# A change to a kernel

A Trainium2 kernel in Tile. Each change is traced through the code before it is run; then its result is given, and at the end why.

## The inputs

From the reference program:

~~~python
kernel_name = 'mk_gnn_preln_d4_gnn_r16_4f8170'
~~~

The reference program's inputs, by name, type and shape:

~~~text
x: float32 [625, 512]
src: int32 [20000]
dst: int32 [20000]
edge_attr_4: float32 [20000, 4]
edge_attr_64: float32 [20000, 64]
edge_attr_8: float32 [20000, 8]
edge_type_8: int32 [20000]
edge_weight: float32 [20000]
L0_gnn_W: float32 [512, 1024]
L0_gnn_b: float32 [512]
L1_gnn_basis0: float32 [4, 512, 512]
L1_gnn_comp0: float32 [8, 4]
L1_gnn_bias0: float32 [512]
L1_gnn_loop0: float32 [512, 512]
L1_gnn_basis1: float32 [4, 512, 512]
L1_gnn_comp1: float32 [8, 4]
L1_gnn_bias1: float32 [512]
L1_gnn_loop1: float32 [512, 512]
L2_gnn_W_up0: float32 [128, 128]
L2_gnn_W_up1: float32 [128, 128]
L2_gnn_W_mlp1: float32 [8, 64]
L2_gnn_W_mlp2: float32 [64, 64]
L2_gnn_W_mlp3: float32 [64, 64]
L2_gnn_W_mlp4: float32 [64, 512]
L2_gnn_W_out0: float32 [256, 128]
L2_gnn_W_out1: float32 [256, 128]
L3_gnn_W1: float32 [1088, 512]
L3_gnn_b1: float32 [512]
L3_gnn_W2: float32 [512, 512]
L3_gnn_b2: float32 [512]
L3_gnn_W3: float32 [1024, 512]
L3_gnn_b3: float32 [512]
L3_gnn_W4: float32 [512, 512]
L3_gnn_b4: float32 [512]
L3_gnn_gamma: float32 [512]
L3_gnn_beta: float32 [512]
~~~

## The kernel

This version passes the check below. Parts that the changes do not touch are left out, as marked.

~~~python
import math
from contextlib import ExitStack, contextmanager
import concourse.bass as bass
import concourse.tile as tile
from concourse import mybir
from concourse.masks import make_identity
from concourse._compat import with_exitstack
F32 = mybir.dt.float32
F16 = mybir.dt.float16
I32 = mybir.dt.int32
AF = mybir.ActivationFunctionType
ALU = mybir.AluOpType
N = 625
E = 20000
D = 512
P = 125
NC = N // P
NT = E // P
G = 4
NG = NT // G
GE = G * P
KD = D // 128
R = 8
NB = 4
MUL = 128
HM = MUL // 2
EPS = 1e-5
# ... lines 28 to 40 stand in the diff
        ea4 = const.tile([P, NT, 4], F32, name="ea4")
        x_all = const.tile([128, NC, D], F32, name="x")
        x = x_all[:P]
        nc.sync.dma_start(dst_i, a["dst"])
        nc.sync.dma_start(src_i, a["src"])
        nc.scalar.dma_start(ew, a["edge_weight"])
        T = 128 // R
        et_r = x_all.rearrange("p c d -> p (c d)")[:, :E // T].bitcast(I32)
        et = a["edge_type_row"]
        nc.sync.dma_start(et_r, bass.AP(
            tensor=et.tensor, offset=et.offset, ap=[[E // T, T], [0, R], [1, E // T]]))
        et_r = et_r.rearrange("p (k e) -> p k e", e=P)
        comp = const.tile([128, 2, NB], F32, name="comp")
        for l in range(2):
            cl = a[f"L1_gnn_comp{l}"]
            nc.scalar.dma_start(comp[:, l, :], bass.AP(
                tensor=cl.tensor, offset=cl.offset, ap=[[0, T], [NB, R], [1, NB]]))
        tile_i = temp.tile([P, NT], I32, name="tile_i")
        nc.gpsimd.iota(tile_i, pattern=[[1, NT]], base=0, channel_multiplier=0)
        iota_i = temp.tile([P, N], I32, name="iota_i")
        nc.gpsimd.iota(iota_i, pattern=[[1, N]], base=0, channel_multiplier=0)
        src_no = temp.tile([P, NC, 128], I32, name="src_no")
        nc.gpsimd.iota(src_no, pattern=[[P, NC], [1, 128]], base=0, channel_multiplier=0)
        row_no = const.tile([128, 1], I32, name="row_no")
        nc.gpsimd.iota(row_no, pattern=[[1, 1]], base=-64, channel_multiplier=1)
        ident = const.tile([128, 128], F32, name="ident")
        make_identity(nc, ident)
        ones = const.tile([P, 1], F32, name="ones")
        nc.vector.memset(ones, 1.0)
        eps = const.tile([P, 1], F32, name="eps")
        nc.vector.memset(eps, EPS)
        two = const.tile([128, 1], F32, name="two")
        nc.vector.memset(two, 2.0)
        tile_f = temp.tile([P, NT], F32, name="tile_f")
        nc.vector.tensor_copy(tile_f, tile_i)
        iota_f = const.tile([P, N], F32, name="iota_f")
        nc.vector.tensor_copy(iota_f, iota_i)
        iota_s = const.tile([P, NC, 128], F16, name="iota_s")
        row = const.tile([128, 1], F32, name="row")
        nc.vector.tensor_copy(row, row_no)
        blk_i = temp.tile([128, T, R], I32, name="blk_i")
        nc.gpsimd.iota(blk_i, pattern=[[-R, T], [-1, R]], base=0, channel_multiplier=1)
        rel_i = temp.tile([128, T, R], I32, name="rel_i")
        nc.gpsimd.iota(rel_i, pattern=[[0, T], [1, R]], base=0, channel_multiplier=0)
        blk = temp.tile([128, T, R], F32, name="blk")
        nc.vector.tensor_copy(blk, blk_i)
        nc.vector.tensor_scalar(blk, blk, 0.0, None, op0=ALU.is_equal)
        rel = temp.tile([128, T, R], F32, name="rel")
        nc.vector.tensor_copy(rel, rel_i)
        nc.vector.tensor_mul(rel, rel, blk)
        rel_no = const.tile([128, 1], F32, name="rel_no")
# ... lines 92 to 112 stand in the diff
        n_far = nc.values_load(far, min_val=0, max_val=E)
    with tc.If(n_far < 1) as ordered:
        gnn_body(tc, a, out, locals_of(locals()), True)
    with ordered.Else():
        gnn_body(tc, a, out, locals_of(locals()), False)
def tiles_chunks(t, near):
    if not near:
        return list(range(NC))
    lo = max(0, math.ceil(t * PACE - SLACK))
    hi = min(N - 1, math.floor((t + 1) * PACE + SLACK))
    return list(range(lo // P, hi // P + 1))
@with_exitstack
# ... lines 125 to 131 stand in the diff
    dram = ctx.enter_context(tc.tile_pool(name=f"dram{sfx}", bufs=1, space=bass.MemoryType.DRAM))
    where = [tiles_chunks(t, near) for t in range(NT)]
    first_t = [min(t for t in range(NT) if c in where[t]) for c in range(NC)]
    last_t = [max(t for t in range(NT) if c in where[t]) for c in range(NC)]
    pools = {}
    @contextmanager
    def banks(name, n_ps):
        with tc.tile_pool(name=f"ps_{name}{sfx}", bufs=n_ps, space=bass.MemoryType.PSUM) as p, \
                tc.tile_pool(name=f"acc_{name}{sfx}", bufs=1, space=bass.MemoryType.PSUM) as q:
            pools.update(ps=p, acc=q)
            yield
    def ps(name):
        return pools["ps"].tile([128, 512], F32, tag="ps", name=name)
    def accs(name):
        return [pools["acc"].tile([P, D], F32, tag=f"acc{c}", name=f"{name}{c}") for c in range(NC)]
    def chunks(v):
        return v.rearrange("(c p) d -> p c d", p=128)
    def bcast(v, n, parts=P):
        return bass.AP(tensor=v.tensor, offset=v.offset, ap=[[0, parts], [1, n]])
    hT = node.tile([128, KD, N], F32, tag="hT", name="hT")
    ef_ap = a["edge_attr_8"]
    def load_rest():
        nc.sync.dma_start(x, a["x"].rearrange("(c p) d -> p c d", p=P))
        nc.sync.dma_start(ea4, a["edge_attr_4"])
    def norm_stats(c, keep=lambda i: i):
        stats = work.tile([P, 6], F32, tag="stats1", name="stats1", bufs=NC)
        mv = work.tile([P, 2], F32, tag="mv1", name="mv1", bufs=NC)
        rstd = work.tile([P, 1], F32, tag="rstd1", name="rstd1", bufs=NC)
        keep(nc.vector.bn_stats(stats, x[:, c, :]))
        keep(nc.vector.bn_aggr(mv, stats))
        nc.scalar.activation(rstd, mv[:, 1:2], AF.Sqrt, bias=eps)
        return mv, rstd
    def norm_relu(h, c, stats, keep=lambda i: i):
        mv, rstd = stats
        off = work.tile([P, 1], F32, tag="off1", name="off1", bufs=NC)
        keep(nc.vector.reciprocal(rstd, rstd))
        keep(nc.vector.scalar_tensor_tensor(off, mv[:, 0:1], -1.0, rstd, op0=ALU.mult, op1=ALU.mult))
        nc.scalar.activation(h[:, c, :], x[:, c, :], AF.Relu, bias=off, scale=rstd)
# ... lines 170 to 174 left out
    def transposed(dst, v, c):
        t = ps("tr")
        for k in range(KD):
            nc.tensor.transpose(t[:, k * P:(k + 1) * P], v[:, k * 128:(k + 1) * 128], ident[:P, :P])
        nc.scalar.copy(dst[:, :, c * P:(c + 1) * P],
                       t[:, :KD * P].rearrange("p (k n) -> p k n", k=KD))
    def one_hot(t, weighted=False):
        o = work.tile([P, N], F32, tag="oh", name="oh", bufs=4)
# ... lines 183 to 185 left out
        if weighted:
            nc.vector.tensor_scalar(o, iota_f[:, cols], dst_f[:, t:t + 1], ew[:, t:t + 1],
                                    op0=ALU.is_equal, op1=ALU.mult)
        else:
            nc.vector.tensor_scalar(o, iota_f[:, cols], dst_f[:, t:t + 1], None, op0=ALU.is_equal)
        return o
    def gather(table, idx, t, dst, **kw):
        return nc.gpsimd.indirect_dma_start(
            out=dst, out_offset=None, in_=table,
            in_offset=bass.IndirectOffsetOnAxis(ap=idx[:, t:t + 1], axis=0), **kw)
# ... lines 196 to 199 left out
    def mish(pool, dst, z, parts, cols):
        def tmp(name):
            return pool.tile([128, 512], F32, tag=name, name=name)[:parts, :cols]
# ... lines 203 to 205 left out
        nc.vector.scalar_tensor_tensor(n, u, 2.0, u, op0=ALU.add, op1=ALU.mult)
        nc.scalar.activation(r, n, AF.Ln, bias=two[:parts])
        nc.scalar.activation(r, r, AF.Exp, scale=-1.0)
        nc.vector.scalar_tensor_tensor(e, n, 2.0, r, op0=ALU.add, op1=ALU.mult)
        nc.gpsimd.tensor_mul(q, n, r)
        nc.vector.scalar_tensor_tensor(q, e, 2.0, q, op0=ALU.subtract, op1=ALU.mult)
        nc.vector.scalar_tensor_tensor(dst, q, -1.0, z, op0=ALU.mult, op1=ALU.mult)
    def store_x():
        nc.sync.dma_start(out.rearrange("(c p) d -> p c d", p=P), x)
    def layer0(wts):
        with tc.tile_pool(name="layer0", bufs=2) as lp:
            wbig = wts.tile([128, 16, D], F32, tag="big", name="w0", bufs=2)
            nc.sync.dma_start(wbig[:, :8, :], chunks(a["L0_gnn_W"]))
            b0 = lp.tile([P, D], F32, name="b0", bufs=1)
            nc.sync.dma_start(b0, bcast(a["L0_gnn_b"], D))
# ... lines 221 to 223 left out
            REST = N - 512
            cnt = accs("cnt")
            rest0, rest1 = ps("rest0"), ps("rest1")
            for t in range(NT):
                os_ = lp.tile([P, N], F16, tag="ohs", name="ohs", bufs=4)
                od = lp.tile([P, N], F16, tag="ohd", name="ohd", bufs=4)
                nc.vector.tensor_scalar(os_, iota_h, src_f[:, t:t + 1], None, op0=ALU.is_equal)
                nc.vector.tensor_scalar(od, iota_h, dst_f[:, t:t + 1], None, op0=ALU.is_equal)
                first, last = t == 0, t == NT - 1
                for c in range(NC):
                    w = os_[:, c * P:(c + 1) * P]
                    nc.tensor.matmul(cnt[c], w, od[:, :512], start=first, stop=last)
# ... lines 236 to 240 left out
            cm = lp.tile([P, NC, N], F32, name="cm", bufs=1)
            for c in range(NC):
                nc.scalar.copy(cm[:, c, :512], cnt[c])
# ... lines 244 to 246 left out
            for c in range(NC):
                for s in range(NC):
                    nc.tensor.matmul(pc[:P, c:c + 1], cm[:, s, c * P:(c + 1) * P], ones,
# ... lines 250 to 253 left out
            mT = lp.tile([128, KD, N], F32, tag="mT", name="mT", bufs=1)
            for c in range(NC):
# ... lines 256 to 262 left out
                nc.vector.tensor_add(x[:, c, :], x[:, c, :], b0)
# ... lines 264 to 270 left out
    def layer1(wts):
        with tc.tile_pool(name="layer1", bufs=2) as lp:
            def relational(l, final):
# ... lines 274 to 277 left out
                comp = lp.tile([128, R * NB], F32, tag="comp", name="comp")
                nc.sync.dma_start(comp, bcast(a[f"L1_gnn_comp{l}"], R * NB, 128))
                bias = lp.tile([P, D], F32, tag="bias1", name="bias1")
                nc.sync.dma_start(bias, bcast(a[f"L1_gnn_bias{l}"], D))
                table = dram.tile([R * N, D], F32, tag=f"rel{l}", name=f"rel{l}")
                for r in range(R):
                    wr = lp.tile([128, KD * D], F32, tag="wr", name="wr")
                    for b in range(NB):
                        bb = basis[:, b * KD:(b + 1) * KD, :].rearrange("p k d -> p (k d)")
                        co = comp[:, r * NB + b:r * NB + b + 1]
                        if b == 0:
                            nc.vector.tensor_scalar_mul(wr, bb, co)
                        else:
                            nc.vector.scalar_tensor_tensor(wr, bb, co, wr, op0=ALU.mult, op1=ALU.add)
                    st = lp.tile([P, NC, D], F32, tag="st", name="st")
                    for c in range(NC):
                        p = ps("rel")
                        for k in range(KD):
                            nc.tensor.matmul(p[:P, :], hT[:, k, c * P:(c + 1) * P], wr[:, k * D:(k + 1) * D],
                                             start=k == 0, stop=k == KD - 1)
                        nc.scalar.copy(st[:, c, :], p[:P, :])
                    nc.sync.dma_start(table[r * N:(r + 1) * N, :].rearrange("(c p) d -> p c d", p=P), st)
                acc = accs(f"agg{l}")
                for c in range(NC):
                    for k in range(KD):
                        nc.tensor.matmul(acc[c], hT[:, k, c * P:(c + 1) * P], loop[:, k, :],
                                         start=k == 0, stop=False)
                for t in range(NT):
                    m = lp.tile([P, D], F32, tag="gath", name="gath", bufs=8)
                    gather(table, row_i, t, m)
                    scatter(acc, t, one_hot(t, weighted=True), m, seeded=True)
                for c in range(NC):
                    if final:
                        nc.vector.tensor_add(x[:, c, :], x[:, c, :], bias)
                        nc.vector.tensor_add(x[:, c, :], acc[c], x[:, c, :])
                    else:
                        nc.vector.tensor_add(h[:, c, :], acc[c], bias)
                        nc.vector.tensor_scalar_max(h[:, c, :], h[:, c, :], 0.0)
                        transposed(hT, h[:, c, :], c)
            h = pre_norm()
            for c in range(NC):
                transposed(hT, h[:, c, :], c)
            relational(0, False)
# ... lines 321 to 334 stand in the diff
                    K = NT // T
# ... lines 336 to 342 stand in the diff
                    ew_k = ew.rearrange("p (t k) -> p k t", k=K)
                    keep = tc.keep_in_program_order
# ... lines 345 to 356 stand in the diff
                            q0 = i * NQ + (i > 0)
                            v = by_k[:, ks, :, q0:q0 + NQ]
# ... lines 359 to 404 stand in the diff
                        if s == NS // 2:
                            h = node.tile([P, NC, D], F32, tag="h", name="h")
                            stats = [norm_stats(c, keep) for c in range(NC)]
                        if s == NS // 2 + 1:
                            for c in range(NC):
                                norm_relu(h, c, stats[c], keep)
                with tc.tile_pool(name="layer0n", bufs=2) as lp, banks("z", 8):
                    w0 = [lp.tile([128, KD, D], F32, name=f"w0{i}", bufs=1) for i in range(2)]
                    for i in range(2):
                        nc.sync.dma_start(w0[i], chunks(a["L0_gnn_W"][i * D:(i + 1) * D, :]))
                    b0 = lp.tile([P, D], F32, name="b0", bufs=1)
                    nc.sync.dma_start(b0, bcast(a["L0_gnn_b"], D))
                    for c in range(NC):
                        transposed(hT, h[:, c, :], c)
                        nc.vector.tensor_add(x[:, c, :], x[:, c, :], b0)
                    pc = ps("pc")
                    for c in range(NC):
                        for s in range(NC):
                            nc.tensor.matmul(pc[:P, c:c + 1], cnt[:, s, c * P:(c + 1) * P], ones,
                                             start=s == 0, stop=s == NC - 1)
                    rc = lp.tile([P, NC], F32, tag="rc", name="rc")
                    nc.vector.tensor_scalar_max(rc, pc[:P, :NC], 1.0)
                    nc.vector.reciprocal(rc, rc)
                    sT = lp.tile([128, KD, N], F32, name="sT", bufs=1)
                    for f in range(KD):
                        for n0, n1 in ((0, 512), (512, N)):
                            p = ps("nsum")
                            for s in range(NC):
                                nc.tensor.matmul(p[:, :n1 - n0], h[:, s, f * 128:(f + 1) * 128],
                                                 cnt[:, s, n0:n1], start=s == 0, stop=s == NC - 1)
                            nc.scalar.copy(sT[:, f, n0:n1], p[:, :n1 - n0])
                    for c in range(NC):
                        for i, v in enumerate((hT, sT)):
                            p = ps("l0")
                            for k in range(KD):
                                nc.tensor.matmul(p[:P, :], v[:, k, c * P:(c + 1) * P], w0[i][:, k, :],
# ... lines 441 to 443 left out
                            else:
                                nc.vector.scalar_tensor_tensor(x[:, c, :], p[:P, :], rc[:, c:c + 1], x[:, c, :],
                                                               op0=ALU.mult, op1=ALU.add)
            with tc.tile_pool(name="layer1n", bufs=1) as lp, banks("y", 3):
# ... lines 448 to 450 left out
                for l in range(2):
# ... lines 452 to 467 left out
                    for s in range(NC + 1):
                        if s < NC:
                            hbs[s] = lp.tile([P, NB, D], F32, tag="hb", name="hb", bufs=2)
                            for b in range(NB):
# ... lines 472 to 477 left out
                                else:
                                    nc.scalar.copy(hbs[s][:, b, :], p[:P, :])
                        if s > 0:
                            hb = hbs.pop(s - 1)
                            if l == 1 and s == NC:
                                h = node.tile([P, NC, D], F32, tag="h", name="h")
                                tab = dram.tile([N, D], F32, tag="up", name="up")
                            for c in range(NC):
                                for b in range(NB):
                                    nc.tensor.matmul(acc[c], adj[:, s - 1, l * NB + b, c * P:(c + 1) * P],
# ... lines 488 to 499 left out
    def layer2():
        with tc.tile_pool(name="layer2", bufs=2) as lp:
# ... lines 502 to 522 left out
            s4 = SILU_2MOM / math.sqrt(64.0)
            nc.vector.tensor_scalar_mul(w4[:, :, :3, :], w4[:, :, :3, :], s4)
            nc.vector.tensor_scalar_mul(w4[:, :, 3, :], w4[:, :, 3, :], s4 / math.sqrt(3.0))
            h = pre_norm()
            tabs = [dram.tile([N, 4 * HM], F32, tag=f"up{hf}", name=f"up{hf}") for hf in range(2)]
            for c in range(NC):
                t = ps("tr2")
                hv = h[:, c, MUL:].rearrange("p (u m) -> p m u", m=3)
                nc.tensor.transpose(t[:, :P], h[:, c, :MUL], ident[:P, :P])
                for m in range(3):
                    nc.tensor.transpose(t[:, (1 + m) * P:(2 + m) * P], hv[:, m, :], ident[:P, :P])
                nc.scalar.copy(hT[:, :, c * P:(c + 1) * P],
# ... lines 535 to 540 left out
                nc.scalar.activation(st, p[:P, :].rearrange("p (k h u) -> p h k u", k=4, h=2), AF.Copy,
                                     scale=1.0 / math.sqrt(MUL))
# ... lines 543 to 546 left out
            def radial(g):
                ef = lp.tile([8, GE], F32, tag="ef", name="ef", bufs=3)
                nc.sync.dma_start(ef, a["edge_attr_8"][:, g * GE:(g + 1) * GE])
                v, scale = ef, 1.0 / math.sqrt(8.0)
# ... lines 551 to 560 left out
            mT = node.tile([128, KD, N], F32, tag="h", name="mT2")
            for hf in range(2):
                acc = accs(f"msg{hf}")
                for g in range(NG):
                    t0 = g * G
                    gt = lp.tile([P, G, 4, HM], F32, tag="gup", name="gup", bufs=3)
                    for j in range(G):
                        gather(tabs[hf], src_i, t0 + j, gt[:, j].rearrange("p k u -> p (k u)"))
# ... lines 569 to 573 left out
                    for i in range(G // 2):
# ... lines 575 to 581 left out
                        nc.scalar.copy(w[:, 2 * i:2 * i + 2].rearrange("p j k u -> p (j k u)"), p[:P, :])
                    y = ea4[:, t0:t0 + G, :]
                    y0 = y[:, :, 0:1, None].to_broadcast([P, G, 2, HM])
                    y1 = y[:, :, 1:4, None].to_broadcast([P, G, 3, HM])
# ... lines 586 to 591 left out
                    nc.vector.tensor_mul(msg[:, :, 1:4, 1, :],
                                         wy[:, :, 1:2, :].to_broadcast([P, G, 3, HM]), gt[:, :, 1:4, :])
                    nc.vector.tensor_mul(q, w[:, :, 1, :], gt[:, :, 0, :])
                    nc.vector.tensor_mul(msg[:, :, 1:4, 0, :],
                                         q[:, :, None, :].to_broadcast([P, G, 3, HM]), y1)
# ... lines 597 to 600 left out
                    for j in range(G):
                        t = t0 + j
# ... lines 603 to 608 left out
            so = 1.0 / (math.sqrt(2.0 * MUL) * 10.0)
            for c in range(NC):
# ... lines 611 to 615 left out
                nc.vector.scalar_tensor_tensor(x[:, c, :MUL], p[:P, :MUL], so, x[:, c, :MUL],
                                               op0=ALU.mult, op1=ALU.add)
                xv = x[:, c, MUL:].rearrange("p (v m) -> p m v", m=3)
                nc.vector.scalar_tensor_tensor(xv, p[:P, MUL:].rearrange("p (m v) -> p m v", m=3), so, xv,
                                               op0=ALU.mult, op1=ALU.add)
    def layer2_weights(pool):
# ... lines 622 to 640 left out
        s4 = SILU_2MOM / math.sqrt(64.0)
        nc.vector.tensor_scalar_mul(w4[:, :3, :], w4[:, :3, :], s4)
        nc.vector.tensor_scalar_mul(w4[:, 3, :], w4[:, 3, :], s4 / math.sqrt(3.0))
        return w_up, w1, w2, w3, w4, w_out, s4, e0
    def ef_of(s, i):
        e = s * 2 * GE + i * P
        return bass.AP(tensor=ef_ap.tensor, offset=ef_ap.offset + e, ap=[[E, 8], [2 * P, G], [1, P]])
    def table_rows(h, c, w_up, tab, bank):
# ... lines 649 to 651 left out
        nc.tensor.transpose(t[:, :P], h[:, c, :MUL], ident[:P, :P])
        for m in range(3):
            nc.tensor.transpose(t[:, (1 + m) * P:(2 + m) * P], hv[:, m, :], ident[:P, :P])
        nc.scalar.copy(hT[:, :, cs], t[:, :4 * P].rearrange("p (k n) -> p k n", k=4))
# ... lines 656 to 659 left out
        nc.scalar.activation(h[:, c, :], p[:P, :], AF.Copy, scale=1.0 / math.sqrt(MUL))
        nc.scalar.dma_start(tab[cs, :], h[:, c, :])
    def layer2_near(w2s, w1ab, wm3a, uh, h, tab, loads):
        W = 32
        NS = NT // (2 * G)
        with tc.tile_pool(name="layer2n", bufs=2) as lp, \
                tc.tile_pool(name="ps2n", bufs=1, space=bass.MemoryType.PSUM) as pp:
            def ps2(name):
                return pp.tile([128, 512], F32, tag="ps", name=name, bufs=2)
            def bank(name):
                return pp.tile([128, 512], F32, tag="tpw", name=name, bufs=4)
            w_up, w1, w2, w3, w4, w_out, s4, e0 = w2s
            hid = {}
            def radial(q, i):
# ... lines 674 to 685 left out
                p = [ps2("mlp") for _ in range(2)]
# ... lines 687 to 693 left out
                for r in range(2):
                    nc.scalar.activation(hid[q][r], p[r][:, :GE], AF.Silu, scale=s4 if i else 1.0 / math.sqrt(8.0))
            for c in range(NC - 2, NC):
                table_rows(h, c, w_up, tab, bank)
            mT = lp.tile([128, 8, N], F32, name="mT2", bufs=1)
            nc.gpsimd.memset(mT, 0.0)
            got, sums, ohs, msgs = {}, {}, {}, {}
            def base_of(g):
                return min(max(math.ceil(g * G * PACE - SLACK), 0), N - W)
            def rows(s):
                got[s] = []
                for j in range(2 * G):
                    got[s].append(lp.tile([P, D], F32, tag="gup", name="gup", bufs=12))
                    gather(tab, src_i, s * 2 * G + j, got[s][-1])
            def hots(s, step):
                ts = slice(s * 2 * G, (s + 1) * 2 * G)
                if step < 2:
                    if step == 0:
                        ohs[s] = (lp.tile([P, 2 * G, 4, W], F32, tag="ohy", name="ohy"),
                                  lp.tile([P, 2 * G, W], F32, tag="eq", name="eq"))
                    g = 2 * s + step
                    b = base_of(g)
                    nc.vector.tensor_tensor(ohs[s][1][:, step * G:(step + 1) * G, :],
                                            iota_f[:, None, b:b + W].to_broadcast([P, G, W]),
                                            dst_f[:, g * G:(g + 1) * G, None].to_broadcast([P, G, W]),
                                            op=ALU.is_equal)
                else:
                    oh, eq = ohs[s]
                    q = slice(2 * step - 4, 2 * step - 2)
                    nc.vector.tensor_mul(oh[:, :, q, :], eq[:, :, None, :].to_broadcast([P, 2 * G, 2, W]),
                                         ea4[:, ts, q, None].to_broadcast([P, 2 * G, 2, W]))
            def product(s, i):
                for r in range(2):
                    rws = slice(r * 64, (r + 1) * 64)
                    p = pp.tile([128, 512], F32, tag="tpw", name="tpw", bufs=4)
# ... lines 729 to 731 left out
                    g = got[s][2 * i + r].rearrange("p (k u) -> p k u", u=MUL)
                    m = lp.tile([P, 2, 4, MUL], F32, tag="msg", name="msg", bufs=7)
                    nc.vector.tensor_mul(m[:, :, 0, :], pv[:, 0:2, :],
                                         g[:, 0:1, :].to_broadcast([P, 2, MUL]))
                    nc.vector.tensor_mul(m[:, :, 1:, :], pv[:, 2:4, None, :].to_broadcast([P, 2, 3, MUL]),
                                         g[:, None, 1:, :].to_broadcast([P, 2, 3, MUL]))
                    msgs[s, 2 * i + r] = m
            def scatter2(s, i):
                g = 2 * s + i // 2
                if i % 2 == 0:
                    sums[g] = pp.tile([128, 3 * MUL], F32, tag="sum", name="sum", bufs=2)
                A = sums[g]
                for j in (2 * i, 2 * i + 1):
                    m, oh = msgs.pop((s, j)), ohs[s][0]
                    done = set()
                    def add(r, c, q, v):
                        nc.tensor.matmul(A[r * W:(r + 1) * W, c * MUL:c * MUL + v.shape[1]], oh[:, j, q, :], v,
                                         start=j % G == 0 and r not in done, stop=j % G == G - 1,
                                         skip_group_check=True, tile_position=(0, r * W))
                        done.add(r)
                    add(0, 0, 0, m[:, 0, 0:3, :].rearrange("p k u -> p (k u)"))
                    add(1, 0, 0, m[:, 0, 3, :])
                    add(2, 0, 2, m[:, 1, 0, :])
                    add(3, 0, 1, m[:, 1, 1, :])
                    add(1, 1, 1, m[:, 1, 0, :])
                    add(2, 1, 3, m[:, 1, 0, :])
                    add(3, 0, 2, m[:, 1, 2, :])
                    add(3, 0, 3, m[:, 1, 3, :])
            def evict(g):
                v = lp.tile([128, 3 * MUL], F32, tag="sv", name="sv")
                for n, c in ((128, 0), (96, 1), (32, 2)):
                    nc.scalar.copy(v[:n, c * MUL:(c + 1) * MUL], sums[g][:n, c * MUL:(c + 1) * MUL])
                sums[g] = v
            def collect(g):
# ... lines 766 to 768 left out
                for n, c in ((128, 0), (96, 1), (32, 2)):
                    nc.tensor.transpose(t[:, o:o + n], v[:n, c * MUL:(c + 1) * MUL], ident[:n, :n])
                    o += n
                b = base_of(g)
                nc.vector.tensor_add(mT[:, :, b:b + W], t[:, :o].rearrange("p (k n) -> p k n", n=W),
                                     mT[:, :, b:b + W])
            last_of = [max(g for g in range(NG) if base_of(g) < (c + 1) * P) for c in range(NC)]
            so = 1.0 / (math.sqrt(2.0 * MUL) * 10.0)
            order = ((0, 3), (5, 4), (2, 7), (6, 1))
            h3 = node.tile([P, NC, D], F32, tag="h", name="h3")
            tabs = [dram.tile([N, D], F32, tag=v, name=v) for v in ("xs", "xd")]
# ... lines 780 to 787 left out
            def nodes(c, step):
                cs = slice(c * P, (c + 1) * P)
                if step == 0:
# ... lines 791 to 795 left out
                    nc.vector.scalar_tensor_tensor(x[:, c, :MUL], p[:P, :MUL], so, x[:, c, :MUL],
                                                   op0=ALU.mult, op1=ALU.add)
                    xv = x[:, c, MUL:].rearrange("p (v m) -> p m v", m=3)
                    nc.vector.scalar_tensor_tensor(xv, p[:P, MUL:].rearrange("p (m v) -> p m v", m=3), so, xv,
                                                   op0=ALU.mult, op1=ALU.add)
# ... lines 801 to 803 left out
                elif step == 2:
                    p = bank("tr3")
                    for k in range(KD):
                        nc.tensor.transpose(p[:, k * P:(k + 1) * P], h3[:, c, k * 128:(k + 1) * 128],
                                            ident[:P, :P])
                    nc.scalar.copy(hT[:, :, cs], p[:, :KD * P].rearrange("p (k n) -> p k n", k=KD))
                else:
# ... lines 811 to 815 left out
                    nc.scalar.copy(st3[:, i, :], p[:P, :])
                    nc.scalar.dma_start(tabs[i][cs, :], st3[:, i, :])
            pairs = [(s, j) for s in range(NS) for j in range(G)]
# ... lines 819 to 822 left out
            for q in range(4):
                hots(0, q)
            LAG = 2
            for i in range(len(pairs) + LAG + 2):
                if i < len(pairs):
# ... lines 828 to 830 left out
                    if 2 <= 2 * q < NS - 2 and step in (1, 3, 5):
                        radial(q + 1, step // 2)
                    if s + 1 < NS:
                        if j == 0:
                            rows(s + 1)
                        hots(s + 1, j)
# ... lines 837 to 858 left out
    def normalized(dst, v):
# ... lines 860 to 865 left out
        nc.scalar.activation(rstd, mv[:, :, 1], AF.Sqrt, bias=eps)
        (nc.vector.reciprocal(rstd, rstd))
        for c in range(NC):
            (nc.vector.tensor_scalar(dst[:, c, :], v[:, c, :], mv[:, c, 0:1], rstd[:, c:c + 1],
                                         op0=ALU.subtract, op1=ALU.mult))
    def layer3(wts):
        with tc.tile_pool(name="layer3", bufs=2) as lp:
# ... lines 873 to 882 left out
            xs = dram.tile([N, D], F32, tag="xs", name="xs")
            xd = dram.tile([N, D], F32, tag="xd", name="xd")
            for i, tab in enumerate((xs, xd)):
                st = lp.tile([P, NC, D], F32, tag="st", name="st3", bufs=1)
                for c in range(NC):
# ... lines 888 to 891 left out
                    if i == 0:
                        nc.scalar.copy(st[:, c, :], p[:P, :])
# ... lines 894 to 901 left out
            def rows(g):
# ... lines 903 to 906 left out
                for j in range(G):
# ... lines 908 to 910 left out
                    gather(xs, src_i, t, a_s)
                    gather(xd, dst_i, t, a_d)
# ... lines 913 to 915 left out
            def first(g, f):
# ... lines 917 to 919 left out
                for j in range(G):
                    nc.tensor.matmul(p[:, j * P:(j + 1) * P], gs[j][:, f * 128:(f + 1) * 128],
                                     ident[:P, :P], start=False, stop=j == G - 1)
# ... lines 923 to 950 left out
            sent(NT - 1, m)
            mT = lp.tile([128, KD, N], F32, tag="zT", name="aT")
# ... lines 953 to 956 left out
            uT = lp.tile([128, KD, N], F32, tag="zT", name="uT")
# ... lines 958 to 979 left out
    def layer3_near(wts, wm2, own, h_tabs, uh):
        keep = tc.keep_in_program_order
        with tc.tile_pool(name="layer3n", bufs=2) as lp, banks("c", 6):
# ... lines 983 to 986 left out
            W = 32
            def base_of(g):
                return min(max(math.ceil(g * G * PACE - SLACK), 0), N - W)
            mT = node.tile([128, KD, N], F32, tag="hT", name="aT")
# ... lines 991 to 1007 left out
            dn = [dn[64:, g, :GE].bitcast(I32) for g in range(NW)]
            def rows(g):
# ... lines 1010 to 1012 left out
                if g < NW:
                    base = min(max(math.floor(g * G * PACE) - 24, 0), N - 64)
                    keep(nc.sync.dma_start(wx[g][:64, :], a["L3_gnn_W1"][2 * D:, :]))
                    keep(nc.sync.dma_start(wx[g][64:, :], xd[base:base + 64, :]))
                    keep(nc.sync.dma_start(dn[g], bcast(a["dst_row"][0, ge], GE, 64)))
                    keep(nc.vector.tensor_scalar(rt[64:, :], dn[g], float(base), row[64:, :],
                                                 op0=ALU.subtract, op1=ALU.is_equal))
# ... lines 1020 to 1022 left out
                for j in range(G):
                    gs.append(lp.tile([P, D], F32, tag="gath", name="g_s", bufs=12))
                    keep(gather(xs, src_i, g * G + j, gs[-1]))
                edges[g] = rt, gs
            def rows_added(g):
                for j in range(G):
                    keep(gather(xd, dst_i, g * G + j, edges[g][1][j], compute_op=ALU.add))
            def bounded(v, parts, cols, tag, bufs):
                u = lp.tile([128, width.get(tag, cols)], F32, tag=tag, name=tag, bufs=bufs)[:parts, :cols]
# ... lines 1032 to 1041 left out
            def times_quotient(v, e):
                n = lp.tile([128, G * D], F32, tag="um", name="n", bufs=1)[:v.shape[0], :v.shape[1]]
                keep(nc.vector.scalar_tensor_tensor(n, e, 2.0, e, op0=ALU.add, op1=ALU.mult))
# ... lines 1045 to 1050 left out
            def first(g):
                rt, gs = edges.pop(g)
                z = lp.tile([128, KD, GE], F32, tag="z", name="z", bufs=3)
                parts = ((0, 1), (2, 3)) if g == 0 else (range(G),)
                zv = flat(z).rearrange("p (a f e) -> p a f e", a=len(parts), f=KD)
                zs[g] = zv
                for n, js in enumerate(parts):
                    cols = slice(js[0] * P, (js[-1] + 1) * P)
                    ne = len(js) * P
                    pf = [ps("z1") for _ in range(KD)]
                    for f in range(KD):
                        half = slice(f % 2 * 64, f % 2 * 64 + 64) if g >= NW else slice(0, 128)
                        w = w1c if g >= NW else wx[g]
                        nc.tensor.matmul(pf[f][:, :ne], w[half, f * 128:(f + 1) * 128], rt[half, cols],
                                         start=True, stop=False)
                    for f in range(KD):
                        fs = slice(f * 128, (f + 1) * 128)
                        for i, j in enumerate(js):
                            nc.tensor.matmul(pf[f][:, i * P:(i + 1) * P], gs[j][:, fs], ident[:P, :P],
                                             start=False, stop=j == js[-1], is_transpose=True)
                        keep(nc.vector.tensor_scalar(zv[:, n, f, :], pf[f][:, :ne], b1[:, f:f + 1], None,
                                                     op0=ALU.add))
# ... lines 1073 to 1086 left out
            def sent(g):
# ... lines 1088 to 1092 left out
                base = base_of(g)
                acc[g] = pools["acc"].tile([128, 128], F32, tag="acc", name="agg3", bufs=2)
                o = work.tile([P, G, W], F32, tag="oh", name="oh")
                nc.vector.tensor_tensor(o, iota_f[:, None, base:base + W].to_broadcast([P, G, W]),
                                        dst_f[:, g * G:(g + 1) * G, None].to_broadcast([P, G, W]),
                                        op=ALU.is_equal)
                for j in range(G):
                    for i in range(KD):
                        nc.tensor.matmul(acc[g][i * W:(i + 1) * W, :], o[:, j, :],
                                         m[:, j, i * 128:(i + 1) * 128], start=j == 0, stop=j == G - 1,
                                         skip_group_check=True, tile_position=(0, i * W))
# ... lines 1104 to 1106 left out
            def collected(g):
                base = base_of(g)
                t = ps("trs")
                nc.tensor.transpose(t[:, :128], acc.pop(g), ident)
                keep(nc.vector.tensor_add(mT[:, :, base:base + W],
                                          t[:, :128].rearrange("p (f n) -> p f n", n=W),
                                          mT[:, :, base:base + W]))
# ... lines 1114 to 1125 left out
            def update_turn(c):
                u = nodes.pop(c)
                t = ps("tr")
                for k in range(KD):
                    nc.tensor.transpose(t[:, k * P:(k + 1) * P], u[:, k * 128:(k + 1) * 128], ident[:P, :P])
# ... lines 1131 to 1150 left out
            def update_root(c):
                y, mv, rstd = nodes[c]
                keep(nc.scalar.activation(rstd, mv[:, 1:2], AF.Sqrt, bias=eps))
            def update_end(c):
# ... lines 1155 to 1157 left out
                for i in range(n):
# ... lines 1159 to 1161 left out
                    keep(nc.vector.scalar_tensor_tensor(x[:, c, cols], y[:, cols], rstd, x[:, c, cols],
                                                        op0=ALU.mult, op1=ALU.add))
# ... lines 1164 to 1236 left out
    if near:
        wts2 = ctx.enter_context(tc.tile_pool(name="wts2", bufs=1))
        w2s, h2, tab2 = layers01_near(wts2)
    else:
        load_rest()
        row_i = node.tile([P, NT], I32, name="row_i")
        iota_h = node.tile([P, N], F16, name="iota_h")
        nc.vector.tensor_copy(iota_h, iota_f)
        et_i = node.tile([P, NT], I32, name="et_i")
        nc.sync.dma_start(et_i, a["edge_type_8"])
        et_f = node.tile([P, NT], F32, name="et_f")
        nc.vector.tensor_copy(et_f, et_i)
        nc.vector.scalar_tensor_tensor(row_i, et_f, float(N), src_f, op0=ALU.mult, op1=ALU.add)
        with banks("a", 3), tc.tile_pool(name="wts01", bufs=2) as wts:
            layer0(wts)
            layer1(wts)
    with tc.tile_pool(name="wts3", bufs=1) as wts:
# ... lines 1254 to 1283 left out
def kernel(**inputs):
# ... lines 1285 to 1287 left out
    def rows_first(v):
        return np.ascontiguousarray(np.swapaxes(v.reshape((NT, P) + v.shape[1:]), 0, 1))
    nc = bacc.Bacc("TRN2", target_bir_lowering=False, num_devices=1)
    arrays, args = {}, {}
    for name, v in inputs.items():
        v = np.asarray(v)
        if name in ("src", "dst", "edge_type_8", "edge_weight", "edge_attr_4"):
            v = rows_first(v)
        elif name in ("edge_attr_8", "edge_attr_64", "L0_gnn_W"):
            v = v.T
        if name == "dst":
# ... lines 1299 to 1309 left out
    out = nc.dram_tensor("out_x", (N, D), F32, kind="ExternalOutput").ap()
# ... lines 1311 to 1314 left out
~~~

## The check

Each version is built for the chip and then run in the instruction-level simulator with its race detector on. The run must end, and the outputs must be finite and agree with the reference within bounds. A version can fail by a data race, a semaphore race, a deadlock, NaN or inf, wrong values, a read of memory that it has not written, or a refusal by the build. The simulator fills memory that was never written with NaN and refuses most reads of bytes that still belong to an earlier tile. Tile gives a tile its slot at its first write; tiles of one tag take their slots in the order in which the code first writes them, while other ready work may be reordered; a deadlock over slots is found when the kernel is built.

## Change 1, to the kernel above

~~~diff
--- before.py
+++ after.py
@@ -28,13 +28,19 @@
 SILU_2MOM = 1.679177
 PACE = P * N / E
 SLACK = 8
+NS = NT // (2 * G)
+STEP = 4
+WT = 12
+WS = (2 * G - 1) * STEP + WT
 def locals_of(v):
-    return [v[k] for k in "src_i dst_i src_f dst_f ew ea4 x iota_f ident ones eps two row iota_s rel_no mine et_r comp".split()]
+    return [v[k] for k in ("src_i dst_i src_f dst_f ew ea4 x iota_f ident ones eps two row iota_s rel_no mine et_r comp rel "
+                           "base_i").split()]
 @with_exitstack
 def tile_gnn(ctx: ExitStack, tc: tile.TileContext, a: dict, out: bass.AP):
     nc = tc.nc
     const = ctx.enter_context(tc.tile_pool(name="const", bufs=1))
-    with tc.tile_pool(name="temp", bufs=1) as temp:
+    with tc.tile_pool(name="temp", bufs=1) as temp, \
+            tc.tile_pool(name="flag", bufs=1, space=bass.MemoryType.PSUM) as flag:
         src_i = const.tile([P, NT], I32, name="src_i")
         dst_i = const.tile([P, NT], I32, name="dst_i")
         ew = const.tile([P, NT], F32, name="ew")
@@ -92,21 +98,45 @@
         nc.vector.reduce_sum(rel_no, rel.rearrange("p t r -> p (t r)"), axis=mybir.AxisListType.X)
         mine = const.tile([128, T], F32, name="mine")
         nc.vector.reduce_sum(mine, blk, axis=mybir.AxisListType.X)
+        top = temp.tile([P, 128], F32, name="top")
+        nc.vector.memset(top, 0.0)
+        nc.vector.memset(top[0:1, :], 1.0)
+        step_i = temp.tile([P, NS, 2 * G], I32, name="step_i")
+        nc.gpsimd.iota(step_i, pattern=[[0, NS], [STEP, 2 * G]], base=0, channel_multiplier=0)
+        step_f = temp.tile([P, NS, 2 * G], F32, name="step_f")
+        nc.vector.tensor_copy(step_f, step_i)
+        nc.vector.tensor_scalar(step_f[:, 0, :], step_f[:, 0, :], -float(STEP), 0.0, op0=ALU.add, op1=ALU.max)
+        nc.vector.tensor_scalar(step_f[:, NS - 1, :], step_f[:, NS - 1, :], float(STEP), float(WS - WT),
+                                op0=ALU.add, op1=ALU.min)
         dst_f = const.tile([P, NT], F32, name="dst_f")
         nc.vector.tensor_copy(dst_f, dst_i)
+        by_s = dst_f.rearrange("p (s j) -> p s j", j=2 * G)
+        rel = x_all.rearrange("p c d -> p (c d)")[:P, -NT:].rearrange("p (s j) -> p s j", j=2 * G)
+        base_i = const.tile([1, NS], I32, name="base_i")
+        base_f = temp.tile([128, NS], F32, name="base_f")
+        pb = flag.tile([128, 512], F32, name="pb")
+        nc.tensor.matmul(pb[:, :NS], top, by_s[:, :, G], start=True, stop=True)
+        nc.vector.tensor_sub(rel, by_s, step_f)
         off = temp.tile([P, NT], F32, name="off")
         nc.vector.scalar_tensor_tensor(off, tile_f, -PACE, dst_f, op0=ALU.mult, op1=ALU.add)
         out_lo = temp.tile([P, NT], F32, name="out_lo")
         nc.vector.tensor_scalar(out_lo, off, -float(SLACK), None, op0=ALU.is_lt)
         nc.vector.tensor_scalar(off, off, PACE + SLACK, None, op0=ALU.is_gt)
         nc.vector.tensor_add(off, off, out_lo)
+        nc.vector.tensor_scalar(base_f, pb[:, :NS], -float(STEP * G + (WT - STEP) // 2), 0.0,
+                                op0=ALU.add, op1=ALU.max)
+        nc.vector.tensor_scalar_min(base_f, base_f, float(N - WS))
+        nc.vector.tensor_copy(base_i, base_f[:1, :])
+        nc.vector.tensor_sub(rel, rel, base_f[:P, :, None].to_broadcast([P, NS, 2 * G]))
+        flat_rel = rel.rearrange("p s j -> p (s j)")
+        nc.vector.scalar_tensor_tensor(off, flat_rel, 0.0, off, op0=ALU.is_lt, op1=ALU.add)
+        nc.vector.scalar_tensor_tensor(off, flat_rel, WT - 1.0, off, op0=ALU.is_gt, op1=ALU.add)
         n_out = const.tile([P, 1], F32, name="n_out")
         nc.vector.reduce_sum(n_out, off, axis=mybir.AxisListType.X)
         far = const.tile([1, 1], I32, name="far")
-        with tc.tile_pool(name="flag", bufs=1, space=bass.MemoryType.PSUM) as fp:
-            pf = fp.tile([128, 512], F32, name="pf")
-            nc.tensor.matmul(pf[:1, :1], n_out, ones, start=True, stop=True)
-            nc.vector.tensor_copy(far, pf[:1, :1])
+        pf = flag.tile([128, 512], F32, name="pf")
+        nc.tensor.matmul(pf[:1, :1], n_out, ones, start=True, stop=True)
+        nc.vector.tensor_copy(far, pf[:1, :1])
         src_f = const.tile([P, NT], F32, name="src_f")
         nc.vector.tensor_copy(src_f, src_i)
         nc.vector.tensor_copy(iota_s, src_no)
@@ -125,7 +155,7 @@
 def gnn_body(ctx: ExitStack, tc: tile.TileContext, a: dict, out: bass.AP, consts, near: bool):
     nc = tc.nc
     (src_i, dst_i, src_f, dst_f, ew, ea4, x, iota_f, ident, ones, eps, two, row, iota_s, rel_no,
-     mine, et_r, comp) = consts
+     mine, et_r, comp, rel, base_i) = consts
     sfx = "n" if near else "g"
     node = ctx.enter_context(tc.tile_pool(name=f"node{sfx}", bufs=1))
     work = ctx.enter_context(tc.tile_pool(name=f"work{sfx}", bufs=2))
@@ -321,14 +351,13 @@
             relational(1, True)
     def layers01_near(wts2):
         NQ = 2 * NB
-        W = 20
-        NS = NT // (2 * G)
         BF16 = mybir.dt.bfloat16
-        low = [min(max(math.ceil(t * PACE - SLACK), 0), N - W) for t in range(NT)]
         with tc.tile_pool(name="adjacency", bufs=1) as bp:
             adj = bp.tile([P, NC, NQ, N], F32, name="adj")
+            nc.gpsimd.memset(adj, 0.0)
             with tc.tile_pool(name="counts", bufs=1) as cp:
                 cnt = cp.tile([P, NC, N], F32, name="cnt")
+                nc.gpsimd.memset(cnt, 0.0)
                 with tc.tile_pool(name="build", bufs=2) as lp, \
                         tc.tile_pool(name="ps_build", bufs=8, space=bass.MemoryType.PSUM) as pp:
                     T = 128 // R
@@ -336,7 +365,6 @@
                     cd = lp.tile([128, T, NQ], F32, name="cd", bufs=1)
                     nc.vector.tensor_mul(cd, mine[:, :, None].to_broadcast([128, T, NQ]),
                                          comp.rearrange("p l b -> p (l b)")[:, None, :].to_broadcast([128, T, NQ]))
-                    oh_r = lp.tile([128, K, P], F32, name="oh_r", bufs=1)
                     parts = lp.tile([P, NT, 3 * NQ + 1], BF16, name="parts", bufs=1)
                     nc.gpsimd.memset(parts[:, :, NQ:NQ + 1], 1.0)
                     by_k = parts.rearrange("p (t k) q -> p k t q", k=K)
@@ -345,12 +373,13 @@
                     def coefficients(k0):
                         ks = slice(k0, min(k0 + 4, K))
                         n = ks.stop - k0
-                        keep(nc.vector.tensor_scalar(oh_r[:, ks, :], et_r[:, ks, :], rel_no, None,
+                        oh_r = lp.tile([128, 4, P], F32, tag="oh_r", name="oh_r")
+                        keep(nc.vector.tensor_scalar(oh_r[:, :n, :], et_r[:, ks, :], rel_no, None,
                                                      op0=ALU.is_equal))
                         p = pp.tile([128, 4, T, NQ], F32, tag="q", name="pco")
                         for k in range(n):
-                            nc.tensor.matmul(p[:P, k], oh_r[:, k0 + k, :], cd, start=True, stop=True)
-                        co = lp.tile([P, 4, T, NQ], F32, tag="co", name="co")[:, :n]
+                            nc.tensor.matmul(p[:P, k], oh_r[:, k, :], cd, start=True, stop=True)
+                        co = lp.tile([P, 4, T, NQ], F32, tag="co", name="co", bufs=1)[:, :n]
                         keep(nc.vector.tensor_mul(co, p[:P, :n],
                                                   ew_k[:, ks, :, None].to_broadcast([P, n, T, NQ])))
                         for i in range(3):
@@ -359,46 +388,47 @@
                             keep(nc.vector.tensor_copy(v, co))
                             if i < 2:
                                 keep(nc.vector.tensor_sub(co, co, v))
+                    flat_rel = rel.rearrange("p s j -> p (s j)")
+                    eq = lp.tile([P, NT, WT], BF16, name="eq", bufs=1)
+                    def hots(t0, t1):
+                        keep(nc.vector.tensor_tensor(
+                            eq[:, t0:t1, :], iota_f[:, None, :WT].to_broadcast([P, t1 - t0, WT]),
+                            flat_rel[:, t0:t1, None].to_broadcast([P, t1 - t0, WT]), op=ALU.is_equal))
+                    hots(0, G)
                     coefficients(0)
-                    end = 0
                     for s in range(NS):
-                        b0 = low[s * 2 * G]
-                        wd = low[(s + 1) * 2 * G - 1] + W - b0
-                        q = [pp.tile([128, NQ + 1, 48], F32, tag="q", name="q") for _ in range(NC)]
+                        q = [pp.tile([128, NQ + 1, WS], F32, tag="q", name="q") for _ in range(NC)]
                         for i in range(2):
-                            eq = lp.tile([P, G, W], BF16, tag="eq", name="eq")
-                            rh = lp.tile([P, G, 3 * NQ + 1, W], BF16, tag="rh", name="rh", bufs=3)
+                            rh = lp.tile([P, G, 3 * NQ + 1, WT], BF16, tag="rh", name="rh", bufs=3)
                             t0 = (2 * s + i) * G
-                            for j in range(G):
-                                nc.vector.tensor_scalar(eq[:, j, :], iota_f[:, low[t0 + j]:low[t0 + j] + W],
-                                                        dst_f[:, t0 + j:t0 + j + 1], None, op0=ALU.is_equal)
                             keep(nc.vector.tensor_mul(
-                                rh, eq[:, :, None, :].to_broadcast([P, G, 3 * NQ + 1, W]),
-                                parts[:, t0:t0 + G, :, None]
-                                .to_broadcast([P, G, 3 * NQ + 1, W])))
+                                rh, eq[:, t0:t0 + G, None, :].to_broadcast([P, G, 3 * NQ + 1, WT]),
+                                parts[:, t0:t0 + G, :, None].to_broadcast([P, G, 3 * NQ + 1, WT])))
                             if s == 0:
+                                hots(*((G, 2 * G), (2 * G, NT))[i])
                                 coefficients(4 + 4 * i)
                             for j in range(G):
                                 t = t0 + j
-                                os_ = lp.tile([P, NC, 128], BF16, tag="ohs", name="ohs", bufs=6)
+                                os_ = lp.tile([P, NC, 128], BF16, tag="ohs", name="ohs", bufs=5)
                                 nc.vector.tensor_scalar(os_, iota_s, src_f[:, t:t + 1], None, op0=ALU.is_equal)
-                                o = low[t] - b0
+                                o = min(max((i * G + j + (s == NS - 1) - (s == 0)) * STEP, 0), WS - WT)
                                 for c in range(NC):
                                     for k in range(3):
                                         q0, n = k * NQ + (k > 0), NQ + (k == 0)
-                                        nc.tensor.matmul(q[c][:, :n, o:o + W], os_[:, c, :],
+                                        nc.tensor.matmul(q[c][:, :n, o:o + WT], os_[:, c, :],
                                                          rh[:, j, q0:q0 + n, :],
                                                          start=i + j + k == 0,
                                                          stop=i == 1 and j == G - 1 and k == 2,
                                                          skip_group_check=True)
-                        old = max(end - b0, 0)
+                        got = lp.tile([P, NC, NQ + 1, WS], F32, tag="got", name="got", bufs=2)
+                        lo, hi = STEP * (s == NS - 1), WS - STEP * (s == 0)
                         for c in range(NC):
-                            for dst, v in ((adj[:, c, :, b0:b0 + wd], q[c][:P, :NQ, :wd]),
-                                           (cnt[:, c, None, b0:b0 + wd], q[c][:P, NQ:, :wd])):
-                                if old:
-                                    nc.vector.tensor_add(dst[:, :, :old], v[:, :, :old], dst[:, :, :old])
-                                nc.scalar.copy(dst[:, :, old:], v[:, :, old:])
-                        end = b0 + wd
+                            nc.scalar.copy(got[:, c, :, lo:hi], q[c][:P, :, lo:hi])
+                        at = nc.values_load(base_i[:1, s:s + 1], engines=(mybir.EngineType.Pool,),
+                                            min_val=0, max_val=N - WS)
+                        for dst, v in ((adj[:, :, :, bass.ds(at, WS)][:, :, :, lo:hi], got[:, :, :NQ, lo:hi]),
+                                       (cnt[:, :, bass.ds(at, WS)][:, :, lo:hi], got[:, :, NQ, lo:hi])):
+                            nc.gpsimd.tensor_add(dst, v, dst)
                         if s == 0:
                             load_rest()
                             w2s = layer2_weights(wts2)
~~~

### Trace

1. The hunks in order.
 - Constants: global `NS=20`, `STEP=4`, `WT=12`, `WS=7*4+12=40`. `locals_of` adds `rel` and `base_i`. PSUM pool `flag` is opened beside `temp`.
 - Setup: adds `top`, `step_i`, `step_f`, `base_i` and `base_f`, PSUM tile `pb`, and a new `rel` in the last 160 columns of `x_all`. Two terms are added to `off`, and `pf` moves into `flag`.
 - `gnn_body`: unpacks two more names.
 - `layers01_near` head: `W`, `NS`, `low` removed; `adj` and `cnt` zeroed on Pool.
 - `coefficients`: `oh_r` becomes a four-row tile with two slots; `co` gets one slot.
 - Main loop: one `eq` of `[P,160,12]`, `rh` of width 12, five `ohs` slots, `q` of `[128,9,40]`, new `got`, a Pool register load, and Pool adds at a dynamic column.

2. Names. The old `rel` temp tile is reduced into `rel_no` before the name is rebound, and `locals_of(locals())` runs later, so the new view is handed over. The tuple ends `comp, rel, base_i` on both sides. The printed `if s == NS // 2` now reads global 20//2=10. No printed line of the function still uses `low`, `end` or the old `W`.

3. Does `rel` collide with `et_r`? `et_r` occupies columns 0 to 1249 of 2560 (`E // T` = 1250). `[:P, -NT:]` is 2400 to 2559. These are disjoint. The slice is negative; ordinary indexing gives those columns, and nothing printed contradicts that.

4. Does `load_rest()` overwrite `rel` too early? It rewrites all of `x`. The readers are `hots(0, G)`, then `hots(4, 8)` at i=0 and `hots(8, 160)` at i=1, all in s=0 before `load_rest()` in code. `coefficients(0)`, `(4)` and `(8)` also finish reading `et_r` there, since K=10. Tile tracks the write after reads on this one tile. The general branch loads `x` at once but reads neither view.

5. The base matmul. `top` is `[125,128]` with row 0 ones, so `pb[m,s] = dst_f[0, 8s+4]` on all 128 rows. The moving operand is `[125,20]` with stride 8. Every row of `top` is written by the first memset. Products are by 1 and 0, so the integers survive. `base_f` subtracts 16+4=20, then clamps to 0..585. `base_i` takes row 0 and `rel` uses `[:P]`. VectorE has a single PSUM input here. `pb` and `pf` have separate tags, so two banks.

6. Do the host offsets equal `step_f`?
 - s=0: device max(4j-4,0) = 0,0,4,...,24; host `(j-1)*4` clamped gives 0,0,4,...,24.
 - s=1 and s=10: 0,4,...,28 on both sides.
 - s=19: device min(4j+4,28) = 4,8,...,28,28; host the same, with `WS - WT`=28.
 They agree everywhere.

7. Do edges fall out of a 12-wide window silently? `rel = dst - step - base`, and `off` gains one for `rel < 0` and one for `rel > 11`. Any such edge makes `n_far >= 1`, selecting the general branch. With pace 3.906, a middle anchor d gives j=0 window d-20..d-9 against an expected d-15.6..d-11.7, and j=7 window d+8..d+19 against d+11.7..d+15.6. At s=0, tile 7 lies near 27..31 in 24..35. At s=19, tile 152 lies near 594..598 in 589..600, and tile 159 in 613..624. Either branch is numerically sound.

8. PSUM accumulation. `q` takes 9*40*4=1440 bytes, within a bank. Only the first matmul has `start`; later windows reach columns whose bits are clear and overwrite them, then accumulate. This is how the Trainium skill's PSUM page describes the bits. At s=0 columns 0..35 are written (24+12), and `hi`=36. At s=19 columns 4..39 are written, and `lo`=4. Middle trips write 0..39. For k=0, n=9 includes the count row; k=1 and 2 use eight rows starting at 9 and 17. All columns copied are therefore written in all nine rows.

9. `got` is written on `lo:hi` for each c and read on the same `lo:hi`. Its two slots are recycled after the Pool adds. Those adds need the copies, the base, the memsets and the earlier adds, so no cycle is formed.

10. Are the Pool adds legal? Both inputs and the output are SBUF fp32; PSUM goes through ScalarE first. The adj operand is `[125,5,8,36 or 40]`, three free dims; `got` has the same shape with strides 360, 40, 1. The Trainium skill's page on VectorE operands names three-dimensional patterns for the tensor-tensor layout, and three free dims fit it. The cnt pair is `[125,5,w]`. Input and output coincide exactly, element for element.

11. Are the bytes initialized and in range? `adj` and `cnt` are fully memset on Pool before the first add. The register is 0..585, so the end is at most 625. Base 0 with s=0 touches 0..35. Neighbouring windows overlap, so add s+1 reads what add s wrote. The GPSIMD page warns about reads of another core's partitions in consecutive Pool instructions; here each partition stays on its own core, and Tile tracks both accesses on `adj` besides. Final matmul readers of `cnt` depend on the same tile; a dynamic slice must count as possibly any column, which Tile's dependency tracking has to provide.

12. Register load. `values_load` names Pool, the only engine using `at`. `base_i` is in `const`, written before the `If`, and still live inside it. Twenty values are short-lived; register allocation is automatic.

13. Slots and order. `oh_r` has three uses over two slots, `co` three over one. The kept VectorE order finishes all of one `co` before the next is written. Tag `q`: pco(0), pco(4), five q, pco(8) make eight, and s=1 reuses the freed ones. Those of its q tiles that take the slot of a first-trip q tile wait on ScalarE copies into `got`. `ohs` with five slots releases one per tile as PE proceeds. No later kept VectorE instruction is needed to free an earlier one.

14. Space in `build`. Before: oh_r 5000 + parts 8000 + cd 512 + co 4096 + eq 320 + rh 12000 + ohs 7680 = 37608. After: 4000+8000+512+2048+3840+7200+6400+14400 = 46400. Growth is 8792 bytes per partition, plus 80 for `base_i`. Known residents are `adj` 100000, `cnt` 12500, about 20.8 KB of constants and 20.2 KB of `node`, giving roughly 200 KB (decimal) against about 208 KiB. `wts2` and `work` are partly left out, so the sum cannot be completed. This is a real residual risk.

15. Weighing. No order, index or initialization fault was found. The remaining doubts are space at build, and how the builder takes the dynamic slice and the Pool-only load. The riskiest access is the dynamic Pool add into `adj`, closed by `min_val=0, max_val=N - WS`, the clamp on `base_f`, and `nc.gpsimd.memset(adj, 0.0)`. The forecast is a pass.

Verdict before the run: it passes the check (chance of passing: 77 in 100).

### Result

The version passed the check.

## Why change 1 passed

A near version read memory that it had not written, or went out of bounds:

~~~text
RuntimeError: Attempt to read data for psum tensor q_218 (id: 4) accessed memory that's partially uninitialized
~~~

From that version to this one:

~~~diff
--- before.py
+++ after.py
@@ -422,10 +422,11 @@
                                                          skip_group_check=True)
                         got = lp.tile([P, NC, NQ + 1, WS], F32, tag="got", name="got", bufs=2)
+                        lo, hi = STEP * (s == NS - 1), WS - STEP * (s == 0)
                         for c in range(NC):
-                            nc.scalar.copy(got[:, c], q[c][:P])
+                            nc.scalar.copy(got[:, c, :, lo:hi], q[c][:P, :, lo:hi])
                         at = nc.values_load(base_i[:1, s:s + 1], engines=(mybir.EngineType.Pool,),
                                             min_val=0, max_val=N - WS)
-                        for dst, v in ((adj[:, :, :, bass.ds(at, WS)], got[:, :, :NQ, :]),
-                                       (cnt[:, :, bass.ds(at, WS)], got[:, :, NQ, :])):
+                        for dst, v in ((adj[:, :, :, bass.ds(at, WS)][:, :, :, lo:hi], got[:, :, :NQ, lo:hi]),
+                                       (cnt[:, :, bass.ds(at, WS)][:, :, lo:hi], got[:, :, NQ, lo:hi])):
                             nc.gpsimd.tensor_add(dst, v, dst)
                         if s == 0:
~~~

The weakest place is the edge of the PSUM window. In the first trip, the offsets `(i * G + j + (s == NS - 1) - (s == 0)) * STEP`, clamped, run 0, 0, 4, ..., 24. With `WT` = 12, the matmuls write columns 0 to 35 of a tile 40 wide. In the last trip they run 4, 8, ..., 28, 28, so columns 4 to 39 are written. Middle trips run 0 to 28 and write all 40.

`lo, hi = STEP * (s == NS - 1), WS - STEP * (s == 0)` gives 0:36, 4:40 and 0:40, which are exactly the written columns. The copy out of `q` and both Pool adds use that same slice.

The near version copied `q[c][:P]` whole. Its message names psum tensor `q_218` as "partially uninitialized"; this is likely a first-trip tile, whose columns 36 to 39 nothing writes. The last trip's columns 0 to 3 would be a like fault, on bytes that still belong to an earlier tile (not run).

The deciding rule is the check's and the message's: a copy's read of never-written PSUM bytes, as here out of `q`, is refused. The extents come from the code. On the destination side, `adj` and `cnt` are zeroed in full, and the base clamp to 0..585 keeps the window inside 625 columns.

The trace in hindsight. The forecast was right. Steps 8 and 9 decided it: they counted the written columns, 0..35, 0..39 and 4..39, and matched `lo:hi` in the copy and the adds. The recount confirms those, the window figures of step 7, the 1440 bytes of one `q` tile, and the 37608 and 46400 bytes of step 14. Step 10 rested on a guess, since it applied the VectorE layout to a Pool add. Step 11 left dynamic-slice tracking to the builder, and step 14 lacked the left-out tiles. The pass settles space, acceptance by the build and simulated ordering, and nothing about the chip.

To carry over. When accumulation windows slide inside a fixed-width PSUM tile and the edge trips clamp or shift their offsets, list the columns written in the first, middle and last trip, and check that each read out of the tile covers only those.
